# A change to a kernel

A Trainium2 kernel in raw Bass. Each change is traced through the code before it is run; then its result is given, and at the end why.

## The inputs

From the reference program:

~~~python
kernel_name = 'mk_flamingo_gated_d1_seqx_r4_3d3011'
~~~

The reference program's inputs, by name, type and shape:

~~~text
x: float32 [4, 512, 512]
ctx_1024: float32 [4, 512, 256]
g_xattn: float32 [1]
g_ffn: float32 [1]
L0_xattn_in_proj_w: float32 [512, 256]
L0_xattn_conv_w: float32 [512, 4]
L0_xattn_conv_b: float32 [512]
L0_xattn_x_proj_w: float32 [48, 512]
L0_xattn_dt_proj_w: float32 [512, 16]
L0_xattn_dt_proj_b: float32 [512]
L0_xattn_A_log: float32 [512, 16]
L0_xattn_D: float32 [512]
L0_ffn_Wr: float32 [32, 512]
L0_ffn_U: float32 [32, 512, 16]
L0_ffn_V: float32 [32, 16, 512]
L0_ffn_attr: float32 [32, 32]
L0_ffn_Wa: float32 [1, 32]
~~~

## The kernel

This version passes the check below. Parts that the changes do not touch are left out, as marked.

~~~python
from contextlib import ExitStack
import concourse.bass as bass
from concourse import mybir
ALU = mybir.AluOpType
ACT = mybir.ActivationFunctionType
F32 = mybir.dt.float32
I32 = mybir.dt.int32
U32 = mybir.dt.uint32
P = 128
Q = 4
EPS = 1e-5
GATE_EPS = 1e-8
START = 16
def flamingo(nc, x, ctx_t, g_xattn, g_ffn, in_w_t, conv_w, conv_b, x_w_t, dt_w_t, dt_b, a_log, d_skip,
             router_t, u_w, v_w, attr_t, attr_w, out):
    B, L, E = x.shape
    DM = ctx_t.shape[1]
    KD = DM // P
    DR = dt_w_t.shape[0]
    NS = a_log.shape[1]
    S = router_t.shape[1]
    R = u_w.shape[1] // S
    AD = attr_t.shape[0]
    TAPS = conv_w.shape[1]
    BROW = 32
    NB = NS // Q
    assert L == E == Q * P and NB == 4 and S * R == Q * P and TAPS == 4
    STAGES = range(-2, B + 1)
    def project_in(st):
        return 0 <= st + 2 < B
    def prepare_in(st):
        return 0 <= st + 1 < B
    def scan_in(st):
        return 0 <= st < B
    def ffn_in(st):
        return 0 <= st - 1 < B
    def turn_kinds(st):
        return ["h"] * ffn_in(st) + ["du"] * prepare_in(st) + ["hug"] * ffn_in(st) + ["z"] * scan_in(st)
    def turns_before(st):
        return sum(prepare_in(s) + Q * len(turn_kinds(s)) for s in STAGES if s < st)
    def turn(st, j, kind):
        if kind == "c":
            return turns_before(st)
        return turns_before(st) + 1 * prepare_in(st) + turn_kinds(st).index(kind) + len(turn_kinds(st)) * j
    with ExitStack() as ctx:
        def sb(name, shape, dt=F32):
            return ctx.enter_context(nc.sbuf_tensor(name, shape, dt))
        def psum(name, shape):
            return ctx.enter_context(nc.psum_tensor(name, shape, F32))
        def sem(name):
            return ctx.enter_context(nc.semaphore(name))
        ident = sb("ident", [P, P])
# ... lines 53 to 65 left out
        u_sb = sb("u_sb", [P, Q, S * R])
        v_sb = sb("v_sb", [P, Q, E])
# ... lines 68 to 83 left out
        du = sb("du", [P, 2, Q, L])
        dut = sb("dut", [P, L])
# ... lines 86 to 88 left out
        zh = sb("zh", [P, L])
        zt = sb("zt", [P, L])
        sz_t = sb("sz_t", [P, 2, Q, E])
        bbc = sb("bbc", [P, 4, L])
        dbu = sb("dbu", [P, 2, Q, L])
        state = sb("state", [P, 2, Q, L])
        acc = sb("acc", [P, 3, Q, E])
        fm = sb("fm", [P, E])
        x2 = sb("x2", [P, E])
# ... lines 98 to 101 left out
        h_t = sb("h_t", [P, Q, P])
# ... lines 103 to 115 left out
        hug = sb("hug", [P, S, R])
        hug_t = sb("hug_t", [P, Q, P])
        ot = sb("ot", [P, E])
        b_rows = nc.dram_tensor("b_rows", [B * NS, L], F32).ap()
        p_da = psum("p_da", [P, 2, L])
        p_st = psum("p_st", [P, 2, E])
        p_in = psum("p_in", [P, L])
        p_dl = psum("p_dl", [P, L])
        p_tr = psum("p_tr", [P, Q, P])
        p_f = psum("p_f", [P, E])
# ... lines 126 to 132 left out
        s_out = sem("out_stored")
        po_c = sem("pool_constants")
        ve_c = sem("dve_constants")
        stood = sem("stood")
        ac_c = sem("act_constants")
        pe_c = sem("pe_constants")
        pe_in = sem("pe_in_projected")
        pe_xd = sem("pe_small_projected")
        pe_dl = sem("pe_dt_projected")
        pe_turn = sem("pe_turned")
        pe_st = sem("pe_states_turned")
        pe_sc = sem("pe_scores")
        pe_hu = sem("pe_hu")
        pe_v = sem("pe_v")
        ac_v = sem("act_conv_started")
        ac_th = sem("act_tanh_v")
        ac_xd = sem("act_small_copied")
        ac_sp = sem("act_softplus")
        ac_du = sem("act_d_u")
        ac_z = sem("act_z")
        ac_turn = sem("act_turn_copied")
        ac_da = sem("act_decay")
        ac_h = sem("act_h")
        ac_sc = sem("act_scores_copied")
        ac_e = sem("act_exp_scores")
        ve_tap = sem("dve_taps")
        ve_u = sem("dve_u")
        ve_dl = sem("dve_delta")
        ve_zs = sem("dve_z_statistics")
        ve_z = sem("dve_z")
        ve_scan = sem("dve_scanned")
        ve_acc = sem("dve_accumulated")
        ve_f = sem("dve_residual_statistics")
        ve_top = sem("dve_top")
        ve_g = sem("dve_gates")
        ve_hug = sem("dve_gated")
        ve_out = sem("dve_out")
        po_dbu = sem("pool_dbu")
        po_du = sem("pool_du")
        po_f = sem("pool_f_scale")
        po_z = sem("pool_z_scale")
        N_W = 14
        block = ctx.enter_context(nc.Block())
        def started(eng, sems):
            for s in sems:
                eng.sem_inc(s, START)
        @block.sync
        def _(eng):
            def load_x(b):
                eng.dma_start(xs[:, b % 3], x[b].rearrange("(c p) l -> p c l", p=P)).then_inc(s_x[b % 3], 16)
            def load_ctx(b):
                eng.dma_start(cx[:, b % 2], ctx_t[b].rearrange("(k p) l -> p k l", p=P)).then_inc(s_cx[b % 2], 16)
# ... lines 185 to 205 left out
            load_x(2)
            in_blocks = in_w_t.rearrange("(k p) e -> p k e", p=P)
            dt_bias = dt_b.rearrange("(a e) -> a e", a=1)
            for st in STAGES:
                if prepare_in(st):
                    b = st + 1
                    eng.wait_ge(ac_xd, START + 2 * b + 2)
                    eng.dma_start(b_rows[b * NS:(b + 1) * NS, :], xb[BROW:BROW + NS, :]).then_inc(s_bst, 16)
                if project_in(st) and st + 2 >= 2:
                    eng.wait_ge(pe_in, START + Q * (st + 1))
                    load_ctx(st + 2)
                if 3 <= st + 1 < B:
                    eng.wait_ge(ve_f, START + 4 * Q * (st - 1))
                    load_x(st + 1)
                if scan_in(st):
                    eng.wait_ge(s_bst, 16 * (st + 1))
                if not (prepare_in(st) or project_in(st) or scan_in(st)):
                    continue
                with eng.Fori(0, Q) as j:
                    if project_in(st):
                        q = j + Q * (st + 2)
                        eng.wait_ge(pe_in, q + START)
                        eng.dma_start(w_in[:, :, :], in_blocks[:, :, bass.ds(j * P, P)]).then_inc(s_win, 16)
                    if prepare_in(st):
                        q = j + Q * (st + 1)
# ... lines 231 to 240 left out
        def _(eng):
# ... lines 242 to 251 left out
            def times_b(st, j, i):
                b, n = st, j * NB + NS * st + i
                eng.wait_ge(s_bbc[i], (j + (Q * b + 1)) * 16)
                eng.wait_ge(ve_scan, (n - 1) * Q + START)
                eng.tensor_tensor(dbu[:, i % 2, :, :], du[:, b % 2, :, :],
                                  bbc[:, i:i + 1, :].to_broadcast([P, Q, L]), ALU.mult).then_inc(po_dbu, 1)
# ... lines 258 to 280 left out
            def times_u(st, j):
                b, q = st + 1, j + Q * (st + 1)
                eng.wait_ge(ve_dl, q + (START + 1))
                eng.wait_ge(ve_u, q + (START + 1))
                if b >= 2:
                    eng.wait_ge(po_dbu, NS * (b - 1) + START)
                eng.tensor_tensor(du[:, b % 2, bass.ds(j, 1), :], delta[:, b % 2, bass.ds(j, 1), :],
                                  u[:, bass.ds(j, 1), :], ALU.mult).then_inc(po_du, 1)
            for st in STAGES:
                if not (prepare_in(st) or ffn_in(st) or scan_in(st)):
                    continue
                if scan_in(st):
                    eng.wait_ge(po_du, START + Q * (st + 1))
                with eng.Fori(0, Q) as j:
                    if scan_in(st):
                        times_b(st, j, 0)
                        times_b(st, j, 1)
# ... lines 298 to 304 left out
                        times_u(st, j)
        @block.tensor
        def _(eng):
            started(eng, [pe_in, pe_xd, pe_dl, pe_turn, pe_st, pe_sc, pe_hu, pe_v])
            eng.wait_ge(po_c, 7)
            eng.wait_ge(s_w, 16 * N_W)
            eng.wait_ge(ve_c, 1)
            eng.matmul(p_f[:, 0:S], wa_wide[:, :], at_sb[:, :], start=True, stop=True).then_inc(pe_c, 1)
            eng.wait_ge(ac_c, 4)
            def in_projection(st, j):
                b, q = st + 2, j + Q * (st + 2)
                eng.wait_ge(s_cx[b % 2], 16 * (b // 2 + 1))
                eng.wait_ge(s_win, (q + 1) * 16)
                eng.wait_ge(ve_tap, q * 3 + START)
                for k in range(KD):
                    mm = eng.matmul(p_in[:, :], w_in[:, k, :], cx[:, b % 2, k, :], start=(k == 0), stop=(k == KD - 1))
                mm.then_inc(pe_in, 1)
            def small_projection(st):
                b = st + 1
                eng.wait_ge(ve_u, START + Q * (b + 1))
                eng.wait_ge(ve_dl, START + Q * b)
                for k in range(Q):
                    mm = eng.matmul(p_dl[0:BROW + NS, :], w_small[:, k, :], u[:, k, :], start=(k == 0), stop=(k == Q - 1))
                mm.then_inc(pe_xd, 1)
                if turn(st, 0, "c"):
                    eng.wait_ge(ac_turn, START + turn(st, 0, "c"))
                for t in range(Q):
                    for k in range(Q):
                        mm = eng.matmul(p_tr[:, 0, t * NS:(t + 1) * NS], u[:, k, t * P:(t + 1) * P], w_c[:, k, :],
                                        start=(k == 0), stop=(k == Q - 1))
                mm.then_inc(pe_turn, 1)
            def dt_projection(st, j):
                b, q = st + 1, j + Q * (st + 1)
                eng.wait_ge(s_wdt, (q + 1) * 32)
                eng.wait_ge(ac_xd, START + 2 * (b + 1))
                eng.wait_ge(ve_dl, q + START)
                eng.matmul(p_dl[:, :], w_dt[:, :], xd[:, :], start=True, stop=True).then_inc(pe_dl, 1)
            def turn_four(source, st, j, kind):
                eng.wait_ge(ac_turn, turn(st, j, kind) + START)
                for k in range(Q):
                    mm = eng.transpose(p_tr[:, k, :], source[:, k * P:(k + 1) * P], ident[:, :])
                mm.then_inc(pe_turn, 1)
            def turn_states(st, j, i):
                n = j * NB + NS * st + i
                for t in range(Q):
                    if t == 0:
                        eng.wait_ge(ve_scan, n * Q + (START + Q))
                    eng.wait_ge(ve_acc, n * Q + (START + t - 1))
                    for k in range(Q):
                        mm = eng.transpose(p_st[:, t % 2, k * P:(k + 1) * P], state[:, i % 2, k, t * P:(t + 1) * P],
                                           ident[:, :])
                    mm.then_inc(pe_st, 1)
            def scores_and_hu(st, j):
                f = j + Q * (st - 1)
                eng.wait_ge(ac_turn, turn(st, j, "h") + (START + 1))
                eng.wait_ge(ve_out, f + START)
                for k in range(Q):
                    mm = eng.matmul(p_f[:, 0:S], h_t[:, k, :], router[:, k, :], start=(k == 0), stop=(k == Q - 1))
                mm.then_inc(pe_sc, 1)
                eng.wait_ge(ac_sc, f + (START + 1))
                for k in range(Q):
                    mm = eng.matmul(p_f[:, :], h_t[:, k, :], u_sb[:, k, :], start=(k == 0), stop=(k == Q - 1))
                mm.then_inc(pe_hu, 1)
            def times_v(st, j):
                f = j + Q * (st - 1)
                eng.wait_ge(ac_turn, turn(st, j, "hug") + (START + 1))
                for k in range(Q):
                    mm = eng.matmul(p_f[:, :], hug_t[:, k, :], v_sb[:, k, :], start=(k == 0), stop=(k == Q - 1))
                mm.then_inc(pe_v, 1)
            for st in STAGES:
                if prepare_in(st):
                    small_projection(st)
                with eng.Fori(0, Q) as j:
                    if project_in(st):
                        in_projection(st, j)
                    if prepare_in(st):
                        dt_projection(st, j)
                    if scan_in(st):
                        turn_states(st, j, 0)
                    if ffn_in(st):
                        eng.wait_ge(ac_h, (j + Q * (st - 1)) + (START + 1))
                        turn_four(h, st, j, "h")
                        scores_and_hu(st, j)
                    if scan_in(st):
                        turn_states(st, j, 1)
                    if prepare_in(st):
                        eng.wait_ge(ac_du, (j + Q * (st + 1)) + (START + 1))
                        turn_four(dut, st, j, "du")
                    if scan_in(st):
                        turn_states(st, j, 2)
                    if ffn_in(st):
                        eng.wait_ge(ve_hug, (j + Q * (st - 1)) + (START + 1))
                        turn_four(hug[:, :, :].rearrange("p s r -> p (s r)"), st, j, "hug")
                        times_v(st, j)
                    if scan_in(st):
                        eng.wait_ge(ve_z, (j + Q * st) + (START + 1))
                        turn_four(zh, st, j, "z")
                        turn_states(st, j, 3)
        @block.scalar
        def _(eng):
            started(eng, [ac_v, ac_th, ac_xd, ac_sp, ac_du, ac_z, ac_turn, ac_da, ac_h, ac_sc, ac_e, s_out])
            eng.wait_ge(s_w, 16 * N_W)
            eng.activation(gx[:, :], gx[:, :], ACT.Tanh).then_inc(ac_c, 1)
            eng.activation(gf[:, :], gf[:, :], ACT.Tanh).then_inc(ac_c, 1)
# ... lines 409 to 412 left out
            def conv_first(st, j):
                q = j + Q * (st + 2)
                eng.wait_ge(pe_in, q + (START + 1))
                eng.wait_ge(ve_u, q + START)
                eng.activation(v[:, :], p_in[:, :], ACT.Identity, bias=cb[:, bass.ds(j, 1)],
                               scale=cw[:, bass.ds(j, 1), TAPS - 1:TAPS].rearrange("p a b -> p (a b)")).then_inc(ac_v, 1)
            def tanh_v(st, j):
                q = j + Q * (st + 2)
                eng.wait_ge(ve_tap, q * 3 + (START + 3))
                eng.activation(th[:, :], v[:, :], ACT.Tanh).then_inc(ac_th, 1)
            def copy_small(st):
                b = st + 1
                eng.wait_ge(pe_xd, START + b + 1)
                eng.wait_ge(pe_dl, START + Q * b)
                eng.activation(xd[0:DR, :], p_dl[0:DR, :], ACT.Copy).then_inc(ac_xd, 1)
                if b:
                    eng.wait_ge(s_bst, 16 * b)
                eng.activation(xb[BROW:BROW + NS, :], p_dl[BROW:BROW + NS, :], ACT.Copy).then_inc(ac_xd, 1)
                eng.wait_ge(pe_turn, START + turn(st, 0, "c") + 1)
                if b >= 2:
                    eng.wait_ge(ve_acc, START + Q * NS * (b - 1))
                eng.activation(c_t[:, b % 2, :, :].rearrange("p t n -> p (t n)"), p_tr[:, 0, 0:Q * NS],
                               ACT.Copy).then_inc(ac_turn, 1)
            def softplus_tail(st, j, part):
                q = j + Q * (st + 1)
                if part == 0:
                    eng.wait_ge(pe_dl, q + (START + 1))
                    eng.wait_ge(ve_dl, q + START)
                    eng.activation(sp[:, :], p_dl[:, :], ACT.Abs).then_inc(ac_sp, 1)
                    eng.wait_ge(ac_sp, q * 3 + (START + 1))
                    eng.activation(sp[:, :], sp[:, :], ACT.Exp, scale=-1.0).then_inc(ac_sp, 1)
                else:
                    eng.wait_ge(ac_sp, q * 3 + (START + 2))
                    eng.activation(sp[:, :], sp[:, :], ACT.Ln, bias=1.0).then_inc(ac_sp, 1)
            def skip(st, j):
                q = j + Q * (st + 1)
                eng.wait_ge(ve_u, q + (START + 1))
                eng.activation(dut[:, :], u[:, bass.ds(j, 1), :].rearrange("p a l -> p (a l)"), ACT.Copy,
                               scale=dsk[:, bass.ds(j, 1)]).then_inc(ac_du, 1)
            def z_half(st, j, part):
                b, q = st, j + Q * st
                if part == 0:
                    eng.wait_ge(s_x[b % 3], 16 * (b // 3 + 1))
                    eng.wait_ge(po_z, q * 4 + (START + 4))
                    eng.wait_ge(ve_z, q + START)
                row = xs[:, b % 3, bass.ds(j, 1), :].rearrange("p a l -> p (a l)")
                eng.activation((zh, zt)[part][:, :], row, (ACT.Identity, ACT.Tanh)[part],
                               bias=zr[:, 3:4], scale=zr[:, 2:3]).then_inc(ac_z, 1)
            def copy_turn(dest, st, j, kind):
                eng.wait_ge(pe_turn, turn(st, j, kind) + (START + 1))
                eng.activation(dest, p_tr[:, :, :], ACT.Copy).then_inc(ac_turn, 1)
            def decay(st, j, i, k):
                b, tile = st, (j * NB + NS * st + i) * Q + k
                eng.wait_ge(ve_scan, tile + (START - 1))
                eng.activation(p_da[:, k % 2, :], delta[:, b % 2, k, :], ACT.Exp,
                               scale=a_neg[:, k, bass.ds(j * NB + i, 1)]).then_inc(ac_da, 1)
            def normed(st, j):
                f = j + Q * (st - 1)
                eng.wait_ge(po_f, f * 3 + (START + 3))
                eng.activation(h[:, :], x2[:, :], ACT.Identity, bias=fr[:, 2:3], scale=fr[:, 1:2]).then_inc(ac_h, 1)
            def copy_scores(st, j):
                f = j + Q * (st - 1)
                eng.wait_ge(pe_sc, f + (START + 1))
                eng.wait_ge(ve_g, f * 9 + START)
                eng.activation(sc[:, :], p_f[:, 0:S], ACT.Copy).then_inc(ac_sc, 1)
            def exp_scores(st, j):
                f = j + Q * (st - 1)
                eng.wait_ge(ve_top, f * 4 + (START + 2))
                eng.activation(ex[:, :], sc[:, :], ACT.Exp, bias=nmx[:, :], accum_out=z_sum[:, :]).then_inc(ac_e, 1)
            def store(st, j):
                f = j + Q * (st - 1)
                eng.wait_ge(ve_out, f + (START + 1))
                eng.dma_start(out[st - 1][bass.ds(j * P, P), :], ot[:, :]).then_inc(s_out, 16)
            for st in STAGES:
                if prepare_in(st):
                    copy_small(st)
                if scan_in(st):
                    eng.wait_ge(ve_dl, START + Q * (st + 1))
                with eng.Fori(0, Q) as j:
                    def decays(i, *ks):
                        if scan_in(st):
                            for k in ks:
                                decay(st, j, i, k)
                    decays(0, 0)
                    if project_in(st):
                        conv_first(st, j)
                    decays(0, 1)
                    if prepare_in(st):
                        skip(st, j)
                    decays(0, 2)
                    if prepare_in(st):
                        softplus_tail(st, j, 0)
                    decays(0, 3)
                    if prepare_in(st):
                        softplus_tail(st, j, 1)
                    if ffn_in(st):
                        normed(st, j)
                    decays(1, 0)
                    if scan_in(st):
                        z_half(st, j, 0)
                    decays(1, 1)
                    if scan_in(st):
                        z_half(st, j, 1)
                    decays(1, 2)
                    if ffn_in(st):
                        eng.wait_ge(pe_hu, (j + Q * (st - 1)) + START)
                        copy_turn(h_t[:, :, :], st, j, "h")
                    decays(1, 3)
                    if ffn_in(st):
                        copy_scores(st, j)
                    decays(2, 0)
                    if ffn_in(st):
                        exp_scores(st, j)
                    decays(2, 1)
                    if project_in(st):
                        tanh_v(st, j)
                    decays(2, 2)
                    if prepare_in(st):
                        b = st + 1
                        if b >= 3:
                            eng.wait_ge(ve_f, START + 4 * Q * (b - 2))
                        copy_turn(acc[:, b % 3, :, bass.ds(j * P, P)], st, j, "du")
                    decays(2, 3)
                    decays(3, 0, 1, 2)
                    if ffn_in(st):
                        eng.wait_ge(pe_v, (j + Q * (st - 1)) + START)
                        copy_turn(hug_t[:, :, :], st, j, "hug")
                    decays(3, 3)
                    if scan_in(st):
                        if st >= 2:
                            eng.wait_ge(ve_f, START + 4 * Q * (st - 1))
                        copy_turn(sz_t[:, st % 2, :, bass.ds(j * P, P)], st, j, "z")
                    if ffn_in(st):
                        store(st, j)
            eng.wait_ge(s_out, START + 16 * Q * B)
        @block.vector
        def _(eng):
            started(eng, [ve_tap, ve_u, ve_dl, ve_zs, ve_z, ve_scan, ve_acc, ve_f, ve_top, ve_g, ve_hug, ve_out])
            eng.wait_ge(s_w, 16 * N_W)
            eng.wait_ge(po_c, 7)
            eng.tensor_copy(wa_wide[:, :], wa_sb[:, :].to_broadcast([AD, P])).then_inc(ve_c, 1)
# ... lines 554 to 572 left out
            def silu_u(st, j):
                b, q = st + 2, j + Q * (st + 2)
                eng.wait_ge(ac_th, q + (START + 1))
                if b:
                    eng.wait_ge(pe_turn, START + turn(b - 2, 0, "c") + 1)
                    eng.wait_ge(po_du, q + (START - Q + 1))
                    eng.wait_ge(ac_du, q + (START - Q + 1))
                eng.scalar_tensor_tensor(out=u[:, bass.ds(j, 1), :].rearrange("p a l -> p (a l)"), in0=th[:, :],
                                         scalar=1.0, in1=v[:, :], op0=ALU.add, op1=ALU.mult).then_inc(ve_u, 1)
# ... lines 582 to 599 left out
            def silu_z(st, j):
                q = j + Q * st
                eng.wait_ge(ac_z, q * 2 + (START + 2))
                eng.scalar_tensor_tensor(out=zh[:, :], in0=zt[:, :], scalar=1.0, in1=zh[:, :], op0=ALU.add,
                                         op1=ALU.mult).then_inc(ve_z, 1)
            def scan(st, j, i, k):
                n = j * NB + NS * st + i
                if k == 0:
                    eng.wait_ge(po_dbu, n + (START + 1))
                    eng.wait_ge(pe_st, (n - 1) * Q + START)
                eng.wait_ge(ac_da, n * Q + (START + k + 1))
                eng.tensor_tensor_scan(state[:, i % 2, k, :], p_da[:, k % 2, :], dbu[:, i % 2, k, :], 0.0,
                                       ALU.mult, ALU.add).then_inc(ve_scan, 1)
            def accumulate(st, j, i, t):
                b, n = st, j * NB + NS * st + i
                eng.wait_ge(pe_st, n * Q + (START + t + 1))
                eng.wait_ge(ve_acc, n * Q + (START + t - Q + 1))
                eng.scalar_tensor_tensor(out=acc[:, b % 3, t, :], in0=p_st[:, t % 2, :],
                                         scalar=c_t[:, b % 2, t, bass.ds(j * NB + i, 1)], in1=acc[:, b % 3, t, :],
                                         op0=ALU.mult, op1=ALU.add).then_inc(ve_acc, 1)
            def residual(st, j):
                b, f = st - 1, j + Q * (st - 1)
                block_b = lambda t, depth: t[:, b % depth, bass.ds(j, 1), :].rearrange("p a l -> p (a l)")
                eng.wait_ge(ve_f, f * 4 + START)
                eng.tensor_tensor(fm[:, :], block_b(acc, 3), block_b(sz_t, 2), ALU.mult).then_inc(ve_f, 1)
                eng.wait_ge(ve_f, f * 4 + (START + 1))
                eng.wait_ge(ac_h, f + START)
                eng.wait_ge(ve_out, f + START)
                eng.scalar_tensor_tensor(out=x2[:, :], in0=fm[:, :], scalar=gx[:, :],
                                         in1=xs[:, b % 3, bass.ds(j, 1), :].rearrange("p a l -> p (a l)"),
                                         op0=ALU.mult, op1=ALU.add).then_inc(ve_f, 1)
                eng.wait_ge(ve_f, f * 4 + (START + 2))
                eng.bn_stats(fst[:, :], x2[:, :]).then_inc(ve_f, 1)
# ... lines 633 to 648 left out
            def gates(st, j):
# ... lines 650 to 674 left out
                made(9)
                eng.wait_ge(pe_hu, f + (START + 1))
                eng.tensor_tensor(hug[:, :, :], p_f[:, :].rearrange("p (s r) -> p s r", r=R),
                                  gw[:, :].unsqueeze(2).to_broadcast([P, S, R]), ALU.mult).then_inc(ve_hug, 1)
            def add_out(st, j):
                f = j + Q * (st - 1)
                eng.wait_ge(pe_v, f + (START + 1))
                eng.wait_ge(s_out, f * 16 + START)
                eng.tensor_tensor(ot[:, :], p_f[:, :], x2[:, :], ALU.add).then_inc(ve_out, 1)
            for st in STAGES:
                if scan_in(st) or ffn_in(st):
                    eng.wait_ge(ac_turn, START + turns_before(st))
                with eng.Fori(0, Q) as j:
                    def scans(i):
                        if scan_in(st):
                            for k in range(Q):
                                scan(st, j, i, k)
                                if i:
                                    accumulate(st, j, i - 1, k)
                    if ffn_in(st):
                        residual(st, j)
                    if scan_in(st):
                        z_statistics(st, j)
                    scans(0)
                    scans(1)
                    if project_in(st):
                        taps(st, j)
                    if ffn_in(st):
                        best_two(st, j)
                    scans(2)
                    if prepare_in(st):
                        softplus(st, j)
                    if scan_in(st):
                        silu_z(st, j)
                    if ffn_in(st):
                        gates(st, j)
                    scans(3)
                    if project_in(st):
                        silu_u(st, j)
                    if ffn_in(st):
                        add_out(st, j)
                    if scan_in(st):
                        for t in range(Q):
                            accumulate(st, j, NB - 1, t)
def kernel(**inputs):
# ... lines 720 to 746 left out
    for name, a in arrays.items():
        a = _np.ascontiguousarray(a)
        maps[f"in_{name}"] = a
        args.append(nc.dram_tensor(f"in_{name}", a.shape, _mybir.dt.from_np(a.dtype), kind="ExternalInput").ap())
    args.append(nc.dram_tensor("out_0", given["x"].shape, _mybir.dt.float32, kind="ExternalOutput").ap())
# ... lines 752 to 755 left out
~~~

## The check

Each version is built for the chip and then run in the instruction-level simulator with its race detector on. The run must end, and the outputs must be finite and agree with the reference within bounds. A version can fail by a data race, a semaphore race, a deadlock, NaN or inf, wrong values, a read of memory that it has not written, or a refusal by the build. The simulator fills memory that was never written with NaN and refuses most reads of bytes that still belong to an earlier tile. The race detector takes semaphore waits and drains, with what follows from them, as order. Queue order serves between TensorE's matmuls and transposes, except in the row-tile case below; on another engine it does not order a compute instruction's write after an earlier compute instruction's read, whatever the distance. It also counts as data races, when nothing orders them, two engines on one PSUM bank and 32-partition quadrant, reads included; two matmuls from different row tiles of one tiling mode into one bank and quadrant; and two Pool instructions in which different Q7 cores both read or both write the same 16 partitions, the cores being counted from each operand's start partition. A wait on an engine's compute instruction covers its earlier compute instructions. Most reads of SBUF or PSUM bytes last written under another tensor's name are refused, padding included.

## Change 1, to the kernel above

~~~diff
--- before.py
+++ after.py
@@ -1,4 +1,4 @@
-from contextlib import ExitStack
+from contextlib import ExitStack, nullcontext
 import concourse.bass as bass
 from concourse import mybir
 ALU = mybir.AluOpType
@@ -25,7 +25,8 @@
     BROW = 32
     NB = NS // Q
     assert L == E == Q * P and NB == 4 and S * R == Q * P and TAPS == 4
-    STAGES = range(-2, B + 1)
+    RUNS = [(st, 0, Q) for st in range(-2, 1)] + [(1, 0, 1), (1, 1, Q)]
+    RUNS += [(st, 0, Q) for st in range(2, B + 1)] + [(B + 1, 0, 1)]
     def project_in(st):
         return 0 <= st + 2 < B
     def prepare_in(st):
@@ -34,14 +35,21 @@
         return 0 <= st < B
     def ffn_in(st):
         return 0 <= st - 1 < B
-    def turn_kinds(st):
-        return ["h"] * ffn_in(st) + ["du"] * prepare_in(st) + ["hug"] * ffn_in(st) + ["z"] * scan_in(st)
-    def turns_before(st):
-        return sum(prepare_in(s) + Q * len(turn_kinds(s)) for s in STAGES if s < st)
-    def turn(st, j, kind):
+    def ffn_end_in(st, j0):
+        return 0 <= Q * (st - 1) + j0 - 1 < Q * B
+    def turn_kinds(run):
+        st = run[0]
+        return ["h"] * ffn_in(st) + ["du"] * prepare_in(st) + ["z"] * scan_in(st) + ["hug"] * ffn_in(st)
+    def turns_before(run):
+        return sum((prepare_in(r[0]) and r[1] == 0) + (r[2] - r[1]) * len(turn_kinds(r)) for r in RUNS if r < run)
+    def turn(run, j, kind):
+        first = turns_before(run)
         if kind == "c":
-            return turns_before(st)
-        return turns_before(st) + 1 * prepare_in(st) + turn_kinds(st).index(kind) + len(turn_kinds(st)) * j
+            return first
+        first += (prepare_in(run[0]) and run[1] == 0) + turn_kinds(run).index(kind)
+        return (j - run[1]) * len(turn_kinds(run)) + first
+    def each_turn(eng, run):
+        return eng.Fori(run[1], run[2]) if run[2] - run[1] > 1 else nullcontext(run[1])
     with ExitStack() as ctx:
         def sb(name, shape, dt=F32):
             return ctx.enter_context(nc.sbuf_tensor(name, shape, dt))
@@ -116,6 +124,7 @@
         hug = sb("hug", [P, S, R])
         hug_t = sb("hug_t", [P, Q, P])
         ot = sb("ot", [P, E])
+        out_rows = out.rearrange("b l e -> (b l) e")
         b_rows = nc.dram_tensor("b_rows", [B * NS, L], F32).ap()
         p_da = psum("p_da", [P, 2, L])
         p_st = psum("p_st", [P, 2, E])
@@ -143,6 +152,7 @@
         pe_st = sem("pe_states_turned")
         pe_sc = sem("pe_scores")
         pe_hu = sem("pe_hu")
+        pe_x2 = sem("pe_x2")
         pe_v = sem("pe_v")
         ac_v = sem("act_conv_started")
         ac_th = sem("act_tanh_v")
@@ -155,6 +165,8 @@
         ac_h = sem("act_h")
         ac_sc = sem("act_scores_copied")
         ac_e = sem("act_exp_scores")
+        ac_hug = sem("act_gated_turned")
+        ac_out = sem("act_out")
         ve_tap = sem("dve_taps")
         ve_u = sem("dve_u")
         ve_dl = sem("dve_delta")
@@ -166,7 +178,6 @@
         ve_top = sem("dve_top")
         ve_g = sem("dve_gates")
         ve_hug = sem("dve_gated")
-        ve_out = sem("dve_out")
         po_dbu = sem("pool_dbu")
         po_du = sem("pool_du")
         po_f = sem("pool_f_scale")
@@ -206,22 +217,23 @@
             load_x(2)
             in_blocks = in_w_t.rearrange("(k p) e -> p k e", p=P)
             dt_bias = dt_b.rearrange("(a e) -> a e", a=1)
-            for st in STAGES:
-                if prepare_in(st):
+            for run in RUNS:
+                st = run[0]
+                if prepare_in(st) and run[1] == 0:
                     b = st + 1
                     eng.wait_ge(ac_xd, START + 2 * b + 2)
                     eng.dma_start(b_rows[b * NS:(b + 1) * NS, :], xb[BROW:BROW + NS, :]).then_inc(s_bst, 16)
-                if project_in(st) and st + 2 >= 2:
+                if project_in(st) and st + 2 >= 2 and run[1] == 0:
                     eng.wait_ge(pe_in, START + Q * (st + 1))
                     load_ctx(st + 2)
-                if 3 <= st + 1 < B:
+                if 3 <= st + 1 < B and run[1] == 0:
                     eng.wait_ge(ve_f, START + 4 * Q * (st - 1))
                     load_x(st + 1)
                 if scan_in(st):
                     eng.wait_ge(s_bst, 16 * (st + 1))
                 if not (prepare_in(st) or project_in(st) or scan_in(st)):
                     continue
-                with eng.Fori(0, Q) as j:
+                with each_turn(eng, run) as j:
                     if project_in(st):
                         q = j + Q * (st + 2)
                         eng.wait_ge(pe_in, q + START)
@@ -286,12 +298,13 @@
                     eng.wait_ge(po_dbu, NS * (b - 1) + START)
                 eng.tensor_tensor(du[:, b % 2, bass.ds(j, 1), :], delta[:, b % 2, bass.ds(j, 1), :],
                                   u[:, bass.ds(j, 1), :], ALU.mult).then_inc(po_du, 1)
-            for st in STAGES:
+            for run in RUNS:
+                st = run[0]
                 if not (prepare_in(st) or ffn_in(st) or scan_in(st)):
                     continue
                 if scan_in(st):
                     eng.wait_ge(po_du, START + Q * (st + 1))
-                with eng.Fori(0, Q) as j:
+                with each_turn(eng, run) as j:
                     if scan_in(st):
                         times_b(st, j, 0)
                         times_b(st, j, 1)
@@ -305,7 +318,7 @@
                         times_u(st, j)
         @block.tensor
         def _(eng):
-            started(eng, [pe_in, pe_xd, pe_dl, pe_turn, pe_st, pe_sc, pe_hu, pe_v])
+            started(eng, [pe_in, pe_xd, pe_dl, pe_turn, pe_st, pe_sc, pe_hu, pe_x2, pe_v])
             eng.wait_ge(po_c, 7)
             eng.wait_ge(s_w, 16 * N_W)
             eng.wait_ge(ve_c, 1)
@@ -319,15 +332,14 @@
                 for k in range(KD):
                     mm = eng.matmul(p_in[:, :], w_in[:, k, :], cx[:, b % 2, k, :], start=(k == 0), stop=(k == KD - 1))
                 mm.then_inc(pe_in, 1)
-            def small_projection(st):
-                b = st + 1
+            def small_projection(run):
+                b = run[0] + 1
                 eng.wait_ge(ve_u, START + Q * (b + 1))
                 eng.wait_ge(ve_dl, START + Q * b)
                 for k in range(Q):
                     mm = eng.matmul(p_dl[0:BROW + NS, :], w_small[:, k, :], u[:, k, :], start=(k == 0), stop=(k == Q - 1))
                 mm.then_inc(pe_xd, 1)
-                if turn(st, 0, "c"):
-                    eng.wait_ge(ac_turn, START + turn(st, 0, "c"))
+                eng.wait_ge(ac_turn, START + turn(run, 0, "c"))
                 for t in range(Q):
                     for k in range(Q):
                         mm = eng.matmul(p_tr[:, 0, t * NS:(t + 1) * NS], u[:, k, t * P:(t + 1) * P], w_c[:, k, :],
@@ -339,70 +351,77 @@
                 eng.wait_ge(ac_xd, START + 2 * (b + 1))
                 eng.wait_ge(ve_dl, q + START)
                 eng.matmul(p_dl[:, :], w_dt[:, :], xd[:, :], start=True, stop=True).then_inc(pe_dl, 1)
-            def turn_four(source, st, j, kind):
-                eng.wait_ge(ac_turn, turn(st, j, kind) + START)
+            def turn_four(source, run, j, kind):
+                eng.wait_ge(ac_turn, turn(run, j, kind) + START)
                 for k in range(Q):
                     mm = eng.transpose(p_tr[:, k, :], source[:, k * P:(k + 1) * P], ident[:, :])
                 mm.then_inc(pe_turn, 1)
-            def turn_states(st, j, i):
+            def turn_states(st, j, i, t):
                 n = j * NB + NS * st + i
-                for t in range(Q):
-                    if t == 0:
-                        eng.wait_ge(ve_scan, n * Q + (START + Q))
-                    eng.wait_ge(ve_acc, n * Q + (START + t - 1))
-                    for k in range(Q):
-                        mm = eng.transpose(p_st[:, t % 2, k * P:(k + 1) * P], state[:, i % 2, k, t * P:(t + 1) * P],
-                                           ident[:, :])
-                    mm.then_inc(pe_st, 1)
-            def scores_and_hu(st, j):
-                f = j + Q * (st - 1)
-                eng.wait_ge(ac_turn, turn(st, j, "h") + (START + 1))
-                eng.wait_ge(ve_out, f + START)
+                if t == 0:
+                    eng.wait_ge(ve_scan, n * Q + (START + Q))
+                eng.wait_ge(ve_acc, n * Q + (START + t - 1))
+                for k in range(Q):
+                    mm = eng.transpose(p_st[:, t % 2, k * P:(k + 1) * P], state[:, i % 2, k, t * P:(t + 1) * P],
+                                       ident[:, :])
+                mm.then_inc(pe_st, 1)
+            def scores(run, j):
+                f = j + Q * (run[0] - 1)
+                eng.wait_ge(ac_turn, turn(run, j, "h") + (START + 1))
+                eng.wait_ge(ac_out, f + START)
                 for k in range(Q):
                     mm = eng.matmul(p_f[:, 0:S], h_t[:, k, :], router[:, k, :], start=(k == 0), stop=(k == Q - 1))
                 mm.then_inc(pe_sc, 1)
-                eng.wait_ge(ac_sc, f + (START + 1))
+            def times_u_weights(st, j, k):
+                if k == 0:
+                    eng.wait_ge(ac_sc, (j + Q * (st - 1)) + (START + 1))
+                mm = eng.matmul(p_f[:, :], h_t[:, k, :], u_sb[:, k, :], start=(k == 0), stop=(k == Q - 1))
+                if k == Q - 1:
+                    mm.then_inc(pe_hu, 1)
+            def turn_gated(run, j):
+                eng.wait_ge(ve_hug, (j + Q * (run[0] - 1)) + (START + 1))
+                turn_four(hug[:, :, :].rearrange("p s r -> p (s r)"), run, j, "hug")
+                eng.matmul(p_f[:, :], ident[:, :], x2[:, :], start=True, stop=False).then_inc(pe_x2, 1)
+            def times_v(j, run):
+                f = j + (Q * (run[0] - 1) - 1)
+                eng.wait_ge(ac_hug, f + (START + 1))
                 for k in range(Q):
-                    mm = eng.matmul(p_f[:, :], h_t[:, k, :], u_sb[:, k, :], start=(k == 0), stop=(k == Q - 1))
-                mm.then_inc(pe_hu, 1)
-            def times_v(st, j):
-                f = j + Q * (st - 1)
-                eng.wait_ge(ac_turn, turn(st, j, "hug") + (START + 1))
-                for k in range(Q):
-                    mm = eng.matmul(p_f[:, :], hug_t[:, k, :], v_sb[:, k, :], start=(k == 0), stop=(k == Q - 1))
+                    mm = eng.matmul(p_f[:, :], hug_t[:, k, :], v_sb[:, k, :], start=False, stop=(k == Q - 1))
                 mm.then_inc(pe_v, 1)
-            for st in STAGES:
-                if prepare_in(st):
-                    small_projection(st)
-                with eng.Fori(0, Q) as j:
+            for run in RUNS:
+                st = run[0]
+                if prepare_in(st) and run[1] == 0:
+                    small_projection(run)
+                with each_turn(eng, run) as j:
+                    after = {}
+                    if ffn_in(st):
+                        after[0, 3] = [lambda: eng.wait_ge(ac_h, (j + Q * (st - 1)) + (START + 1)),
+                                       lambda: turn_four(h, run, j, "h")]
+                        after[1, 0] = [lambda: scores(run, j)]
+                        for k, at in enumerate([(1, 1), (1, 2), (1, 3), (2, 0)]):
+                            after[at] = [lambda k=k: times_u_weights(st, j, k)]
+                        after[3, 1] = [lambda: turn_gated(run, j)]
+                    if prepare_in(st):
+                        after[2, 1] = [lambda: eng.wait_ge(ac_du, (j + Q * (st + 1)) + (START + 1)),
+                                       lambda: turn_four(dut, run, j, "du")]
+                    if scan_in(st):
+                        after[2, 3] = [lambda: eng.wait_ge(ve_z, (j + Q * st) + (START + 1)),
+                                       lambda: turn_four(zh, run, j, "z")]
                     if project_in(st):
                         in_projection(st, j)
                     if prepare_in(st):
                         dt_projection(st, j)
-                    if scan_in(st):
-                        turn_states(st, j, 0)
-                    if ffn_in(st):
-                        eng.wait_ge(ac_h, (j + Q * (st - 1)) + (START + 1))
-                        turn_four(h, st, j, "h")
-                        scores_and_hu(st, j)
-                    if scan_in(st):
-                        turn_states(st, j, 1)
-                    if prepare_in(st):
-                        eng.wait_ge(ac_du, (j + Q * (st + 1)) + (START + 1))
-                        turn_four(dut, st, j, "du")
-                    if scan_in(st):
-                        turn_states(st, j, 2)
-                    if ffn_in(st):
-                        eng.wait_ge(ve_hug, (j + Q * (st - 1)) + (START + 1))
-                        turn_four(hug[:, :, :].rearrange("p s r -> p (s r)"), st, j, "hug")
-                        times_v(st, j)
-                    if scan_in(st):
-                        eng.wait_ge(ve_z, (j + Q * st) + (START + 1))
-                        turn_four(zh, st, j, "z")
-                        turn_states(st, j, 3)
+                    if ffn_end_in(st, run[1]):
+                        times_v(j, run)
+                    for i in range(NB):
+                        for t in range(Q):
+                            if scan_in(st):
+                                turn_states(st, j, i, t)
+                            for step in after.get((i, t), []):
+                                step()
         @block.scalar
         def _(eng):
-            started(eng, [ac_v, ac_th, ac_xd, ac_sp, ac_du, ac_z, ac_turn, ac_da, ac_h, ac_sc, ac_e, s_out])
+            started(eng, [ac_v, ac_th, ac_xd, ac_sp, ac_du, ac_z, ac_turn, ac_da, ac_h, ac_sc, ac_e, ac_hug, ac_out, s_out])
             eng.wait_ge(s_w, 16 * N_W)
             eng.activation(gx[:, :], gx[:, :], ACT.Tanh).then_inc(ac_c, 1)
             eng.activation(gf[:, :], gf[:, :], ACT.Tanh).then_inc(ac_c, 1)
@@ -420,15 +439,15 @@
                 q = j + Q * (st + 2)
                 eng.wait_ge(ve_tap, q * 3 + (START + 3))
                 eng.activation(th[:, :], v[:, :], ACT.Tanh).then_inc(ac_th, 1)
-            def copy_small(st):
-                b = st + 1
+            def copy_small(run):
+                b = run[0] + 1
                 eng.wait_ge(pe_xd, START + b + 1)
                 eng.wait_ge(pe_dl, START + Q * b)
                 eng.activation(xd[0:DR, :], p_dl[0:DR, :], ACT.Copy).then_inc(ac_xd, 1)
                 if b:
                     eng.wait_ge(s_bst, 16 * b)
                 eng.activation(xb[BROW:BROW + NS, :], p_dl[BROW:BROW + NS, :], ACT.Copy).then_inc(ac_xd, 1)
-                eng.wait_ge(pe_turn, START + turn(st, 0, "c") + 1)
+                eng.wait_ge(pe_turn, START + turn(run, 0, "c") + 1)
                 if b >= 2:
                     eng.wait_ge(ve_acc, START + Q * NS * (b - 1))
                 eng.activation(c_t[:, b % 2, :, :].rearrange("p t n -> p (t n)"), p_tr[:, 0, 0:Q * NS],
@@ -458,9 +477,9 @@
                 row = xs[:, b % 3, bass.ds(j, 1), :].rearrange("p a l -> p (a l)")
                 eng.activation((zh, zt)[part][:, :], row, (ACT.Identity, ACT.Tanh)[part],
                                bias=zr[:, 3:4], scale=zr[:, 2:3]).then_inc(ac_z, 1)
-            def copy_turn(dest, st, j, kind):
-                eng.wait_ge(pe_turn, turn(st, j, kind) + (START + 1))
-                eng.activation(dest, p_tr[:, :, :], ACT.Copy).then_inc(ac_turn, 1)
+            def copy_turn(dest, run, j, kind):
+                eng.wait_ge(pe_turn, turn(run, j, kind) + (START + 1))
+                return eng.activation(dest, p_tr[:, :, :], ACT.Copy).then_inc(ac_turn, 1)
             def decay(st, j, i, k):
                 b, tile = st, (j * NB + NS * st + i) * Q + k
                 eng.wait_ge(ve_scan, tile + (START - 1))
@@ -479,75 +498,72 @@
                 f = j + Q * (st - 1)
                 eng.wait_ge(ve_top, f * 4 + (START + 2))
                 eng.activation(ex[:, :], sc[:, :], ACT.Exp, bias=nmx[:, :], accum_out=z_sum[:, :]).then_inc(ac_e, 1)
-            def store(st, j):
-                f = j + Q * (st - 1)
-                eng.wait_ge(ve_out, f + (START + 1))
-                eng.dma_start(out[st - 1][bass.ds(j * P, P), :], ot[:, :]).then_inc(s_out, 16)
-            for st in STAGES:
-                if prepare_in(st):
-                    copy_small(st)
+            def copy_out(st, j):
+                f = j + (Q * (st - 1) - 1)
+                eng.wait_ge(pe_v, f + (START + 1))
+                eng.wait_ge(s_out, f * 16 + START)
+                eng.activation(ot[:, :], p_f[:, :], ACT.Copy).then_inc(ac_out, 1)
+                eng.wait_ge(ac_out, f + (START + 1))
+                eng.dma_start(out_rows[bass.ds(f * P, P), :], ot[:, :]).then_inc(s_out, 16)
+            for run in RUNS:
+                st = run[0]
+                if prepare_in(st) and run[1] == 0:
+                    copy_small(run)
                 if scan_in(st):
                     eng.wait_ge(ve_dl, START + Q * (st + 1))
-                with eng.Fori(0, Q) as j:
-                    def decays(i, *ks):
-                        if scan_in(st):
-                            for k in ks:
-                                decay(st, j, i, k)
-                    decays(0, 0)
-                    if project_in(st):
-                        conv_first(st, j)
-                    decays(0, 1)
-                    if prepare_in(st):
-                        skip(st, j)
-                    decays(0, 2)
-                    if prepare_in(st):
-                        softplus_tail(st, j, 0)
-                    decays(0, 3)
-                    if prepare_in(st):
-                        softplus_tail(st, j, 1)
-                    if ffn_in(st):
-                        normed(st, j)
-                    decays(1, 0)
-                    if scan_in(st):
-                        z_half(st, j, 0)
-                    decays(1, 1)
-                    if scan_in(st):
-                        z_half(st, j, 1)
-                    decays(1, 2)
-                    if ffn_in(st):
+                with each_turn(eng, run) as j:
+                    after = {}
+                    def put(at, step):
+                        after.setdefault(at, []).append(step)
+                    def copy_h():
                         eng.wait_ge(pe_hu, (j + Q * (st - 1)) + START)
-                        copy_turn(h_t[:, :, :], st, j, "h")
-                    decays(1, 3)
-                    if ffn_in(st):
-                        copy_scores(st, j)
-                    decays(2, 0)
-                    if ffn_in(st):
-                        exp_scores(st, j)
-                    decays(2, 1)
-                    if project_in(st):
-                        tanh_v(st, j)
-                    decays(2, 2)
-                    if prepare_in(st):
+                        copy_turn(h_t[:, :, :], run, j, "h")
+                    def copy_du():
                         b = st + 1
                         if b >= 3:
                             eng.wait_ge(ve_f, START + 4 * Q * (b - 2))
-                        copy_turn(acc[:, b % 3, :, bass.ds(j * P, P)], st, j, "du")
-                    decays(2, 3)
-                    decays(3, 0, 1, 2)
-                    if ffn_in(st):
-                        eng.wait_ge(pe_v, (j + Q * (st - 1)) + START)
-                        copy_turn(hug_t[:, :, :], st, j, "hug")
-                    decays(3, 3)
-                    if scan_in(st):
+                        copy_turn(acc[:, b % 3, :, bass.ds(j * P, P)], run, j, "du")
+                    def copy_z():
                         if st >= 2:
                             eng.wait_ge(ve_f, START + 4 * Q * (st - 1))
-                        copy_turn(sz_t[:, st % 2, :, bass.ds(j * P, P)], st, j, "z")
+                        copy_turn(sz_t[:, st % 2, :, bass.ds(j * P, P)], run, j, "z")
+                    def copy_gated():
+                        f = j + Q * (st - 1)
+                        eng.wait_ge(pe_v, f + START)
+                        copy_turn(hug_t[:, :, :], run, j, "hug")
+                        eng.sem_inc(stood, 1)
+                        eng.wait_ge(ac_turn, turn(run, j, "hug") + (START + 1))
+                        eng.sem_inc(ac_hug, 1)
+                    if project_in(st):
+                        put((0, 0), lambda: conv_first(st, j))
+                        put((2, 0), lambda: tanh_v(st, j))
+                    if prepare_in(st):
+                        put((0, 1), lambda: skip(st, j))
+                        put((0, 2), lambda: softplus_tail(st, j, 0))
+                        put((0, 3), lambda: softplus_tail(st, j, 1))
+                        put((3, 0), copy_du)
+                    if scan_in(st):
+                        put((1, 0), lambda: z_half(st, j, 0))
+                        put((1, 1), lambda: z_half(st, j, 1))
+                        put((3, 2), copy_z)
                     if ffn_in(st):
-                        store(st, j)
+                        put((0, 3), lambda: normed(st, j))
+                        put((1, 2), copy_h)
+                        put((1, 3), lambda: copy_scores(st, j))
+                        put((2, 3), lambda: exp_scores(st, j))
+                        put((3, 3), copy_gated)
+                    if ffn_end_in(st, run[1]):
+                        after[0, 3] = [lambda: copy_out(st, j)] + after.get((0, 3), [])
+                    for i in range(NB):
+                        for k in range(Q):
+                            if scan_in(st):
+                                decay(st, j, i, k)
+                            for step in after.get((i, k), []):
+                                step()
             eng.wait_ge(s_out, START + 16 * Q * B)
         @block.vector
         def _(eng):
-            started(eng, [ve_tap, ve_u, ve_dl, ve_zs, ve_z, ve_scan, ve_acc, ve_f, ve_top, ve_g, ve_hug, ve_out])
+            started(eng, [ve_tap, ve_u, ve_dl, ve_zs, ve_z, ve_scan, ve_acc, ve_f, ve_top, ve_g, ve_hug])
             eng.wait_ge(s_w, 16 * N_W)
             eng.wait_ge(po_c, 7)
             eng.tensor_copy(wa_wide[:, :], wa_sb[:, :].to_broadcast([AD, P])).then_inc(ve_c, 1)
@@ -574,7 +590,7 @@
                 b, q = st + 2, j + Q * (st + 2)
                 eng.wait_ge(ac_th, q + (START + 1))
                 if b:
-                    eng.wait_ge(pe_turn, START + turn(b - 2, 0, "c") + 1)
+                    eng.wait_ge(pe_turn, START + turn((b - 2, 0, Q if b - 2 != 1 else 1), 0, "c") + 1)
                     eng.wait_ge(po_du, q + (START - Q + 1))
                     eng.wait_ge(ac_du, q + (START - Q + 1))
                 eng.scalar_tensor_tensor(out=u[:, bass.ds(j, 1), :].rearrange("p a l -> p (a l)"), in0=th[:, :],
@@ -624,7 +640,7 @@
                 eng.tensor_tensor(fm[:, :], block_b(acc, 3), block_b(sz_t, 2), ALU.mult).then_inc(ve_f, 1)
                 eng.wait_ge(ve_f, f * 4 + (START + 1))
                 eng.wait_ge(ac_h, f + START)
-                eng.wait_ge(ve_out, f + START)
+                eng.wait_ge(pe_x2, f + START)
                 eng.scalar_tensor_tensor(out=x2[:, :], in0=fm[:, :], scalar=gx[:, :],
                                          in1=xs[:, b % 3, bass.ds(j, 1), :].rearrange("p a l -> p (a l)"),
                                          op0=ALU.mult, op1=ALU.add).then_inc(ve_f, 1)
@@ -676,21 +692,19 @@
                 eng.wait_ge(pe_hu, f + (START + 1))
                 eng.tensor_tensor(hug[:, :, :], p_f[:, :].rearrange("p (s r) -> p s r", r=R),
                                   gw[:, :].unsqueeze(2).to_broadcast([P, S, R]), ALU.mult).then_inc(ve_hug, 1)
-            def add_out(st, j):
-                f = j + Q * (st - 1)
-                eng.wait_ge(pe_v, f + (START + 1))
-                eng.wait_ge(s_out, f * 16 + START)
-                eng.tensor_tensor(ot[:, :], p_f[:, :], x2[:, :], ALU.add).then_inc(ve_out, 1)
-            for st in STAGES:
+            for run in RUNS:
+                st = run[0]
                 if scan_in(st) or ffn_in(st):
-                    eng.wait_ge(ac_turn, START + turns_before(st))
-                with eng.Fori(0, Q) as j:
-                    def scans(i):
-                        if scan_in(st):
-                            for k in range(Q):
+                    eng.wait_ge(ac_turn, START + turns_before((st, 0, Q)))
+                with each_turn(eng, run) as j:
+                    def scans(i, between=None):
+                        for k in range(Q):
+                            if scan_in(st):
                                 scan(st, j, i, k)
                                 if i:
                                     accumulate(st, j, i - 1, k)
+                            if k == 1 and between:
+                                between(st, j)
                     if ffn_in(st):
                         residual(st, j)
                     if scan_in(st):
@@ -699,20 +713,16 @@
                     scans(1)
                     if project_in(st):
                         taps(st, j)
-                    if ffn_in(st):
-                        best_two(st, j)
-                    scans(2)
+                    scans(2, best_two if ffn_in(st) else None)
                     if prepare_in(st):
                         softplus(st, j)
                     if scan_in(st):
                         silu_z(st, j)
+                    scans(3)
                     if ffn_in(st):
                         gates(st, j)
-                    scans(3)
                     if project_in(st):
                         silu_u(st, j)
-                    if ffn_in(st):
-                        add_out(st, j)
                     if scan_in(st):
                         for t in range(Q):
                             accumulate(st, j, NB - 1, t)
~~~

### Trace

1. Hunks in order.
 - `RUNS` replaces `STAGES`, with stage 1 split into (1,0,1) and (1,1,4) and a tail (B+1,0,1). `turn_kinds` puts "z" before "hug". `turns_before` compares run tuples. `each_turn` gives a `Fori` or a bare integer.
 - New names: `out_rows`, `pe_x2`, `ac_hug`, `ac_out`. `ve_out` is gone.
 - Sync and Pool: the loops go over runs.
 - PE: `turn_states` is one t per call. The U matmuls are spread out. `turn_gated` adds an identity matmul of x2 into p_f. `times_v` moves one turn later with `start=False`.
 - ACT: `copy_out` replaces the store, an `after` table orders the steps, and `copy_gated` increments `stood` and `ac_hug`.
 - DVE: `silu_u` uses a run tuple in its `turn`, `residual` waits on `pe_x2`, `add_out` is removed, the stage wait uses `turns_before((st, 0, Q))`, and `best_two` and `gates` move.

2. Do the new run indices cover every output block? `ffn_end_in(st, run[1])` gives -1 for (1,0,1), so it is false. For (1,1,4) j=1..3 gives f=0..2. For (2,0,4) f=3..6. For (B+1,0,1) f=4B-1. `out_rows[bass.ds(f * P, P), :]` starts at row 128f, up to 512B-128, which lies inside B*512 rows. Every f occurs once.

3. Do the turn orders agree? PE places h at (0,3), du at (2,1), z at (2,3) and hug at (3,1). ACT copies h at (1,2), du at (3,0), z at (3,2) and hug at (3,3). Both follow `["h"], ["du"], ["z"], ["hug"]`.
 Counts with B at least 3 (`load_x(2)`): run -2 has no turns. Run -1 has c plus 4 du = 5. Run 0 has c plus 4*(du, z) = 9. So 14 turns precede stage 1. Run (1,0,1) has c plus h, du, z, hug = 5.

4. Is p_f safe across the split accumulation? The seed matmul follows `eng.wait_ge(ve_hug, ...)`, so DVE has finished reading p_f for the gated product. It uses `start=True`, which clears the bank's bits. `times_v` adds with `start=False`. Between the two, PE writes p_in, p_dl, p_tr and p_st only. The declared PSUM tensors add up to 2+2+1+1+1+1 = 8 banks of 2 KiB, so p_f has its own bank. The Trainium skill's PSUM page says the bits change only by TensorE instructions, so no other engine disturbs the bits. Both operands, ident and x2, are SBUF fp32, and the output is 512 fp32 columns.

5. Is p_f overwritten before `copy_out` reads it? `scores` waits `ac_out, f + START`, that is, copies 0..f-1 done. `copy_out` waits for `pe_v` before its read. The ot overwrite waits `s_out, f * 16 + START`, so store f-1 has landed. The store waits `ac_out, f + (START + 1)`. These accesses are ordered.

6. Does x2 survive until its readers end? `residual` waits `ac_h, f + START` and `pe_x2, f + START`. The latter follows PE's `ve_hug` wait for f-1, which also covers DVE's earlier `bn_stats` read. `hug_t` is overwritten only after `pe_v, f + START`, and is read after `ac_hug`. That increment follows a wait on the completed copy.
 The other incrementers of `stood` are in omitted lines and are not guessed at.

7. Does the final one-trip run end? With `ac_hug` at START+4B, PE issues `times_v` for f=4B-1, ACT copies and stores it, and the closing wait needs START+64B. If that point is reached, the counts match.

8. Does the interleaving itself block a normal turn? ACT waits for the h turn after decay (1,2). PE reaches it after `turn_states` (0,3), which needs accumulate (0,1), hence scan (1,1) and decay (1,1), already issued. For z, PE at (2,3) needs accumulate (2,1), hence decay (3,1), which follows the du copy at (3,0). The du turn is at PE (2,1), which needs only accumulates of block 1. For hug, PE (3,1) needs `gates` after scans(3), and ACT waits for hug only after decay (3,3). The printed lines show no cycle inside a turn.

9. What does DVE wait for before each run? The line is `eng.wait_ge(ac_turn, START + turns_before((st, 0, Q)))`. The tuple is not the loop's `run`. The sum runs over `for r in RUNS if r < run`.
 - st=0: the tuple (0,0,4) is an entry of RUNS. The runs below it are -2 and -1, so the wait is 16+5=21, which the earlier run supplies.
 - st=1: the tuple is (1,0,4), which is not in RUNS. Python compares (1,0,1) < (1,0,4) as true, because 1 < 4 in the third place. (1,1,4) < (1,0,4) is false. So the sum is 14+5=19 and the wait is for 35.
 - st=2: (2,0,4) is an entry and counts both parts of stage 1.
 `silu_u` names `(b - 2, 0, Q if b - 2 != 1 else 1)`, which does match the first part of stage 1. The stage wait has no such choice.

10. Can `ac_turn` reach 35 before DVE enters run (1,0,1)? After stage 0 it is 16+14=30. `copy_small` adds the c copy: its `ve_acc` wait for b=2 is START+64, met by stage 0's accumulates, so 31 is reachable. The remaining four are h, du, z and hug of this same run.
 The h copy needs `normed`, whose `po_f` count follows the statistics that DVE's `residual` makes inside the run. Even sooner, ACT's decay (0,2) has tile 64+2 and waits `ve_scan` at START+65, while DVE has issued only 64 scans. ACT stops there, short of any copy after c.
 PE stops at `turn_states` for n=16, which waits `ve_scan` at START+68. DVE holds at 35 and is the only engine that increments `ve_scan`.

11. Could a different B avoid it? The wait runs when `scan_in(1)` or `ffn_in(1)` holds. Even without c and du, run (1,0,1) contributes h and hug, both dependent on DVE's work in that run. The cycle does not depend on timing.

12. Forecast: the p_f accumulation and the shifted output appear ordered. On every schedule, however, DVE should stop before run (1,0,1), waiting for turn copies that need its own scans and residual. ACT stops on `ve_scan`, and PE behind it. No earlier fault shows in the printed lines of stages -2 to 0, so a deadlock is expected first.

Verdict before the run: it deadlocks (chance of passing: 3 in 100).

### Result

The version deadlocked.

~~~text
DeadlockException: Deadlock detected!
simulate(): machine quiescent with 6 timeline(s) still parked — deadlock:
  Core 0: DVE waits for ACT, ACT waits for DVE.
  The program has branches, so an instruction said to be still to come may never run.
  Core 0: DVE is stuck at I-3938 (EventSemaphore, just before kernel.py:640): act_turn_copied (Sem134) is 31 and must be >= 35. ACT I-2509 (Activation, kernel.py:482) would add 1, but comes 16 instructions after I-2484, where ACT is stuck; 17 more instructions would add to it.
  Core 0: ACT is stuck at I-2484 (Activation, kernel.py:486): dve_scanned (Sem146) is 80 and must be >= 81. DVE I-3960 (TensorScalarPtr, kernel.py:627) would add 1, but comes 12 instructions after I-3938, where DVE is stuck; 63 more instructions would add to it.
  Core 0: PE is stuck at I-1239 (EventSemaphore, just before kernel.py:365): dve_scanned (Sem146) is 80 and must be >= 84. DVE I-3960 (TensorScalarPtr, kernel.py:627) would add 1, but comes 12 instructions after I-3938, where DVE is stuck; 63 more instructions would add to it.
  Core 0: PL is stuck at I-504 (EventSemaphore, just before kernel.py:274): dve_residual_statistics (Sem148) is 16 and must be >= 20. DVE I-3939 (TensorTensor, kernel.py:640) would add 1, but comes 1 instruction after I-3938, where DVE is stuck; 19 more instructions would add to it.
  ... the rest is left out
~~~

## Trying a fix

Steps 9 and 10 found it: `act_turn_copied` is 31 and DVE needs 35, while `dve_scanned` is 80 and ACT needs 81. A repair must count turns below a real entry of `RUNS`. Passing `run` does so at the sole faulty call; `silu_u` already names stage 1's first part.

~~~diff
--- before.py
+++ after.py
@@ -696,5 +696,5 @@
                 st = run[0]
                 if scan_in(st) or ffn_in(st):
-                    eng.wait_ge(ac_turn, START + turns_before((st, 0, Q)))
+                    eng.wait_ge(ac_turn, START + turns_before(run))
                 with each_turn(eng, run) as j:
                     def scans(i, between=None):
~~~

Run (1,0,1) now waits for 30, which stage 0 supplies. Run (1,1,4) waits for 35; the last of those copies, hug, needs only DVE work already issued in (1,0,1), so no new cycle arises. Other stages keep their counts, and the c, du and z copies stay covered. What remains is a fault the deadlock hid: the seeded p_f sum, the late output or the uses of `stood` in left-out lines. The printed lines show none, so a pass is likely. Chance of passing: 84 in 100.

The patched version passed the check.

The pass confirms the cause and cures the fault; the patched version was not run on a chip. At run (1,1,4), `turns_before(run)` also holds DVE until the first turn's hug copy, which is more order than the printed uses of the copies need. "A repair must count turns below a real entry of `RUNS`" is too strong: for stage 1 any bound that sorts above stage 0's entry and not above (1,0,1) serves, for example `(st, 0, 0)`, which is no entry of `RUNS`. No other printed call needs mending.

## Why change 1 failed

The deciding rule comes from the code: Python tuple order, and a wait whose increments depend on the waiter. Before the change `if s < st` compared whole stages, so a stage never counted itself. A chip would hang too: the Trainium skill's overview gives each engine its own instruction stream, synchronised through semaphores, and its page on debugging hangs lists an unsatisfiable set of waits as a cause.

The trace in hindsight. Steps 9 and 10 decided the case and hold: the first compared the tuples, the second supplied the cycle.

Step 6 left the other users of `stood` open because those lines are left out. `copy_gated` first occurs in the blocked run and lies past ACT's stop, so the failing version never reached it. The patched version ran through it, and through what steps 5, 7 and 8 say of stage 1 and later turns, with no fault reported. The trace named no second fault, and none showed.

To carry over. When a loop is split into tuple-keyed runs and wait counts come from `r < run`, check that a tuple meant to count the earlier stages alone sorts above all their runs and above no part of its own stage. Evaluate the wait for the split stage by hand against what other engines can supply before the waiter moves.
